# A change to a kernel

A Trainium2 kernel in Tile for eight cores. Each change is traced through the code before it is run; then its result is given, and at the end why.

## The inputs

From the reference program:

~~~python
kernel_name = 'mk_conv_preact_d2_conv_nhwc1024_r4_c8eeff'
~~~

The reference program's inputs, by name, type and shape, before any split over the cores:

~~~text
x: bfloat16 [32, 16, 16, 256]
L0_conv_Wq: bfloat16 [256, 256]
L0_conv_Wk: bfloat16 [256, 256]
L0_conv_Wv: bfloat16 [256, 256]
L0_conv_bv: bfloat16 [256]
L0_conv_Wo: bfloat16 [256, 256]
L0_conv_bo: bfloat16 [256]
L0_conv_logit_scale: bfloat16 [16, 1, 1]
L0_conv_cpb_w1: bfloat16 [128, 2]
L0_conv_cpb_b1: bfloat16 [128]
L0_conv_cpb_w2: bfloat16 [16, 128]
L1_conv_w_qkv0: bfloat16 [256, 768]
L1_conv_w_out0: bfloat16 [256, 256]
L1_conv_w_qkv1: bfloat16 [256, 768]
L1_conv_w_out1: bfloat16 [256, 256]
~~~

## The kernel

This version passes the check below.

~~~python
import math
from contextlib import ExitStack
import numpy as np
import ml_dtypes
from concourse.kernels.custom_comms.operand import get_peer_info
from concourse.libnrt import ArmIdentity
from concourse import mybir
import concourse.bass as bass
F32 = mybir.dt.float32
BF = mybir.dt.bfloat16
AF = mybir.ActivationFunctionType
ALU = mybir.AluOpType
NI = 4
SKEW = 3
P2P = (2, 3)
NODE = 128
PAS = {a.logical: a.pa for a in (ArmIdentity(i, n=NODE) for i in range(NODE))}
SAFE = 4.0
def input_shard_spec():
    return {"x": (("core_a", "core_b", "hbm"), None, None, None)}
def _consts():
    p = np.arange(128)
    cols = {}
    parts = []
    n = 0
    def add(name, a):
        nonlocal n
        full = np.zeros((128, a.shape[1]), np.float32)
        full[: a.shape[0]] = a
        cols[name] = (n, a.shape[1])
        n += a.shape[1]
        parts.append(full)
    q = np.arange(128)
    w, r, c = q // 64, (q // 8) % 8, q % 8
    src = r * 16 + (8 * w + c + 4) % 16
    P1 = np.zeros((128, 128))
    P1[src, q] = 1
    add("P1", P1)
    add("ident", np.eye(128))
    add("P2", P1.T)
    ss = np.zeros((128, 2, 32))
    for ch in range(2):
        for j in range(32):
            ss[:, ch, j] = (j % 16) == ch * 8 + p // 16
    add("ss", ss.reshape(128, 64))
    bd = ((p[:, None] % 32) // 16 == np.arange(32)[None, :] // 16) / 16.0
    add("bd", bd)
    vm = np.zeros((128, 2, 256))
    for s in range(2):
        vm[:, s, :] = (((p // 16) % 2) == s)[:, None]
    add("vm", vm.reshape(128, 512))
    m = np.zeros((16, 16), np.int32)
    cnt = 0
    for hs in ((0, -8), (-8, -4), (-4, None)):
        for ws in ((0, -8), (-8, -4), (-4, None)):
            m[hs[0] : hs[1], ws[0] : ws[1]] = cnt
            cnt += 1
    m = m.reshape(2, 8, 2, 8).transpose(0, 2, 1, 3).reshape(2, 2, 64)
    wm = np.zeros((2, 64, 2, 64))
    for t in range(2):
        for ww in range(2):
            wm[ww, :, t, :] = m[t, ww][:, None] == m[t, ww][None, :]
    add("wm", wm.reshape(128, 128))
    bi = np.zeros((64, 2, 2, 128))
    hc = p // 16
    for ch in range(2):
        for par in range(2):
            for j in range(32):
                bi[j, ch, par] = (hc + ch * 8 == j % 16) & (hc % 2 == par)
        for j in range(16):
            bi[32 + j, ch, 0] = hc + ch * 8 == j
    add("bi", bi.reshape(64, 512))
    add("one2", np.ones((2, 128)))
    qd = ((q // 8) % 8 // 4) * 2 + (q % 8) // 4
    ga = np.zeros((128, 128))
    for g in range(4):
        for ww in range(2):
            ga[32 * g + 8 * ww] = w == ww
            for k in range(4):
                ga[32 * g + 8 * ww + 1 + k] = (w == ww) & (qd == k)
    add("ga", ga)
    cb = np.concatenate(parts, 1).astype(ml_dtypes.bfloat16)
    grp = (p[:, None] // 8 == p[None, :] // 8).astype(np.float32)
    G = grp / 8.0
    v = np.arange(7, -8, -1, dtype=np.float32) / 7 * 8.0
    f = np.sign(v) * np.log2(np.abs(v) + 1.0) / 3.0
    f = np.broadcast_to(f, (128, 15))
    mk = np.zeros((128, 4))
    for k in range(2):
        mk[:, k] = (p // 16) % 2 == k
        mk[:, 2 + k] = (p // 32) % 2 == k
    cf = np.concatenate([G, mk], 1).astype(np.float32)
    f = np.array(f, np.float32)
    pen = np.zeros((128, 2, 4, 64))
    qd = qd[:64]
    for t in range(2):
        for ww in range(2):
            for k in range(4):
                ok = wm[ww, np.argmax(qd == k), t, :]
                for g in range(4):
                    pen[32 * g + 8 * ww + 1 + k, t] = (ok - 1) * 4096.0
    pen = pen.reshape(128, 512).astype(ml_dtypes.bfloat16)
    return cb, cols, cf, pen, f
def kernel(tc, ins, outs):
    nc = tc.nc
    out = outs[0]
    x = ins["x"]
    cb_np, cols, cf_np, pen_np, f_np = _consts()
    cb_d = nc.inline_tensor(cb_np, name="cb_tab")
    cf_d = nc.inline_tensor(cf_np, name="cf_tab")
    f_d = nc.inline_tensor(f_np, name="f_tab")
    pen_d = nc.inline_tensor(pen_np, name="pen_tab")
    with ExitStack() as es:
        const = es.enter_context(tc.sbuf_pool(name="const", bufs=1))
        big = es.enter_context(tc.sbuf_pool(name="big", bufs=1))
        wk = es.enter_context(tc.sbuf_pool(name="wk", bufs=1))
        sm = es.enter_context(tc.sbuf_pool(name="sm", bufs=8))
        ps = es.enter_context(tc.psum_pool(name="ps", bufs=4))
        pS = es.enter_context(tc.psum_pool(name="pS", bufs=1))
        x_sb = const.tile([128, NI, 2, 256], BF, name="x_sb")
        cb = const.tile([128, cb_np.shape[1]], BF, name="cb")
        cf = const.tile([128, cf_np.shape[1]], F32, name="cf")
        w4 = const.tile([128, 4, 2, 256], BF, name="w4")
        xf = x.rearrange("b h w c -> (h w) b c")
        def ld_x(eng, dst, b0, b1, part):
            if part == 0:
                eng.dma_start(out=dst[:, b0:b1, 0, :], in_=xf[64:192, b0:b1])
            elif part == 1:
                eng.dma_start(out=dst[0:64, b0:b1, 1, :], in_=xf[192:256, b0:b1])
            else:
                eng.dma_start(out=dst[64:128, b0:b1, 1, :], in_=xf[0:64, b0:b1])
        def ld_w(eng, dst, i):
            nm_ = ["Wq", "Wk", "Wv", "Wo"][i]
            eng.dma_start(out=dst[:, i, :, :], in_=ins["L0_conv_" + nm_].rearrange("(a p) i -> p a i", p=128))
        def ld_small(engs, small):
            ls, w1, b1, w2, f15 = small
            engs[0].dma_start(out=w1[:], in_=ins["L0_conv_cpb_w1"][:, :])
            engs[1].dma_start(out=b1[:], in_=ins["L0_conv_cpb_b1"].rearrange("(p o) -> p o", o=1))
            engs[0].dma_start(out=f15[:], in_=f_d[:, :])
            engs[2].dma_start(out=ls[0:16, :], in_=ins["L0_conv_logit_scale"].rearrange("h a b -> h (a b)"))
            engs[3].dma_start(out=w2[:], in_=ins["L0_conv_cpb_w2"][:, :])
        def small_tiles(pool, tag):
            return [
                pool.tile([p, n], dt, name=nm_, tag=nm_ if tag is None else f"{tag}{nm_}")
                for p, n, nm_, dt in (
                    (16, 1, "ls", BF),
                    (128, 2, "w1", BF),
                    (128, 1, "b1", BF),
                    (16, 128, "w2", BF),
                    (128, 15, "f15", F32),
                )
            ]
        tc.mark_branch_hint_location("row_maxima", "LikelyTaken", [mybir.EngineType.PE])
        small = small_tiles(const, None)
        lsr = const.tile([1, 16], BF, name="lsr")
        bv = const.tile([128, 2], BF, name="bv")
        bo = const.tile([1, 256], BF, name="bo")
        nc.sync.dma_start(out=lsr[:], in_=ins["L0_conv_logit_scale"].rearrange("h a b -> (a b) h"))
        nc.scalar.dma_start(out=cb[:, 0:256], in_=cb_d[:, 0:256])
        ld_x(nc.sync, x_sb, 0, 1, 0)
        ld_x(nc.scalar, x_sb, 0, 1, 1)
        ld_x(nc.sync, x_sb, 0, 1, 2)
        nc.scalar.preload_act_table_set("natural_log_exp_and_others")
        ld_small([nc.gpsimd, nc.gpsimd, nc.gpsimd, nc.gpsimd], small)
        nc.gpsimd.dma_start(out=cf[:], in_=cf_d[:, :])
        ld_w(nc.sync, w4, 0)
        ld_w(nc.scalar, w4, 1)
        for i in range(3):
            ld_x(nc.sync, x_sb, 1, 2, i)
        ld_w(nc.scalar, w4, 2)
        nc.sync.dma_start(out=cb[:, 256:], in_=cb_d[:, 256:])
        for i in range(3):
            ld_x(nc.sync, x_sb, 2, NI, i)
        ld_w(nc.sync, w4, 3)
        nc.gpsimd.dma_start(out=bv[:], in_=ins["L0_conv_bv"].rearrange("(c p) -> p c", p=128))
        nc.gpsimd.dma_start(out=bo[:], in_=ins["L0_conv_bo"].rearrange("(o c) -> o c", o=1))
        wqkv = const.tile([128, 2, 2, 768], BF, name="wqkv")
        wout = const.tile([128, 2, 2, 256], BF, name="wout")
        for i in range(2):
            nc.sync.dma_start(out=wqkv[:, i, :, :], in_=ins[f"L1_conv_w_qkv{i}"].rearrange("(k p) o -> p k o", p=128))
        for i in range(2):
            nc.sync.dma_start(out=wout[:, i, :, :], in_=ins[f"L1_conv_w_out{i}"].rearrange("(k p) o -> p k o", p=128))
        class K:
            pass
        def views(cb, cf, x, w4, small):
            def C(name):
                o, n = cols[name]
                return cb[:, o : o + n]
            K.ident, K.P1, K.P2, K.bd, K.one2, K.ga = C("ident"), C("P1"), C("P2"), C("bd"), C("one2"), C("ga")
            K.ssm = C("ss").rearrange("p (c j) -> p c j", c=2)
            K.vm = C("vm").rearrange("p (s c) -> p s c", s=2)
            K.wm = C("wm").rearrange("p (t n) -> p t n", t=2)
            K.bi = C("bi").rearrange("p (c a n) -> p c a n", c=2, a=2)
            K.G1, K.mq = cf[:, 0:128], cf[:, 130:132]
            K.x, K.w4 = x, w4
            K.ls, K.w1, K.b1, K.w2, K.f15 = small
        wz = const.tile([128, 512], BF, name="wz")
        nc.vector.memset(wz[:], 0.0)
        pw = ps.tile([128, 512], F32, name="pw", tag="mm")
        for i in range(5):
            nc.tensor.matmul(pw[:], wz[:, 0:128], wz[:], start=True, stop=True)
        epsb = const.tile([128, 1], F32, name="epsb")
        nc.vector.memset(epsb[:], 1e-5)
        c40 = const.tile([128, 1], F32, name="c40")
        nc.vector.memset(c40[:], 40.0)
        marks = {}
        m8 = const.tile([128, 1], F32, name="m8")
        nc.vector.memset(m8[:], -8.0)
        lsf = const.tile([64, 1], F32, name="lsf")
        nc.vector.memset(lsf[:], 8.0 * math.log(2.0))
        nm = const.tile([128, NI, 512], BF, name="nm")
        nc.vector.memset(nm[:], 0.0)
        lmax = const.tile([1, 1], F32, name="lmax")
        nc.vector.tensor_reduce(lmax[:], lsr[:], axis=mybir.AxisListType.X, op=ALU.max)
        flag = const.tile([1, 1], mybir.dt.int32, name="flag")
        nc.vector.tensor_scalar(flag[:], lmax[:], SAFE, None, op0=ALU.is_gt)
        wT = const.tile([128, 2, 4, 256], BF, name="wT")
        def weight_T(i):
            pt = ps.tile([128, 2, 256], BF, name="pt", tag="mm")
            for k in range(2):
                for a in range(2):
                    nc.tensor.transpose(pt[:, k, a * 128 : (a + 1) * 128], K.w4[:, i, a, k * 128 : (k + 1) * 128], K.ident)
            if i % 2:
                nc.scalar.copy(wT[:, :, i, :], pt[:])
            else:
                nc.vector.tensor_copy(wT[:, :, i, :], pt[:])
        E = const.tile([128, 4, 2, 4, 64], BF, name="E")
        th = const.tile([128, 16, 64], F32, name="th")
        def log_scale():
            nc.vector.tensor_scalar(
                lsf[0:16, :], K.ls[:], math.log(100.0), 8.0 * math.log(2.0), op0=ALU.min, op1=ALU.add
            )
        def setup_sigma(loop=False):
            w1f = const.tile([128, 3], F32, name="w1f", tag="w1f")
            nc.vector.tensor_copy(w1f[:, 0:2], K.w1[:])
            nc.vector.tensor_copy(w1f[:, 2:3], K.b1[:])
            pre = const.tile([128, 15, 15], F32, name="pre", tag="pre")
            pre2 = const.tile([128, 15, 15], F32, name="pre2", tag="pre2")
            nc.vector.tensor_scalar(
                pre[:], K.f15[:].unsqueeze(2).to_broadcast([128, 15, 15]), w1f[:, 0:1], w1f[:, 2:3], op0=ALU.mult, op1=ALU.add
            )
            nc.vector.scalar_tensor_tensor(
                pre2[:], K.f15[:].unsqueeze(1).to_broadcast([128, 15, 15]), w1f[:, 1:2], pre[:], op0=ALU.mult, op1=ALU.add
            )
            hT = const.tile([128, 8, 15, 8], BF, name="hT", tag="hT")
            for cn in range(8):
                if cn % 2:
                    nc.scalar.activation(hT[:, cn], pre2[:, :, 7 - cn : 15 - cn], AF.Relu)
                else:
                    nc.vector.tensor_scalar_max(hT[:, cn], pre2[:, :, 7 - cn : 15 - cn], 0.0)
            w2p = ps.tile([128, 16], BF, name="w2p", tag="mm")
            nc.tensor.transpose(w2p[:], K.w2[:], K.ident[0:16, 0:16])
            w2T = const.tile([128, 16], BF, name="w2T", tag="w2T")
            nc.vector.tensor_copy(w2T[:], w2p[:])
            yield
            thv = th[:].rearrange("p (g c a) n -> p c g a n", g=4, c=2)
            if loop:
                with tc.For_i(0, 8, 1) as rn:
                    hs = wk.tile([128, 8, 8, 8], BF, name="hs", tag="B1")
                    nc.vector.tensor_copy(hs[:], hT[:, :, bass.ds(7 - rn, 8), :])
                    pb = ps.tile([128, 8, 16], F32, name="pb", tag="mm")
                    for cn in range(8):
                        for w in range(2):
                            nc.tensor.matmul(
                                pb[w * 64 : w * 64 + 64, cn, :],
                                hs[:, cn].rearrange("p a b -> p (a b)"),
                                w2T[:],
                                start=True,
                                stop=True,
                            )
                    for c in range(2):
                        nc.vector.tensor_scalar(
                            thv[:, c, :, :, bass.ds(rn * 8, 8)],
                            pb[:].rearrange("p n (c g a) -> p c g a n", c=2, g=4)[:, c],
                            -40.0,
                            40.0,
                            op0=ALU.max,
                            op1=ALU.add,
                        )
            for half in range(0 if loop else 2):
                pb = ps.tile([128, 32, 16], F32, name="pb", tag="mm")
                for nn in range(32):
                    n = half * 32 + nn
                    rn, cn = n // 8, n % 8
                    lt = hT[:, cn, 7 - rn : 15 - rn, :].rearrange("p a b -> p (a b)")
                    for w in range(2):
                        marks["pb"] = nc.tensor.matmul(pb[w * 64 : w * 64 + 64, nn, :], lt, w2T[:], start=True, stop=True)
                for c in range(2):
                    nc.scalar.activation(
                        thv[:, c, :, :, half * 32 : half * 32 + 32],
                        pb[:].rearrange("p n (c g a) -> p c g a n", c=2, g=4)[:, c],
                        AF.Relu,
                        bias=c40[:],
                    )
            yield
            yield
            yield
            with ExitStack() as order:
                if not loop:
                    order.enter_context(tc.issue_after(marks["a"].ins))
                for hv in [slice(0, 16)] if loop else [slice(0, 8), slice(8, 16)]:
                    thf = th[:, hv].rearrange("p h n -> p (h n)")
                    nc.scalar.activation(thf, thf, AF.Exp, scale=-1.0, bias=c40[:])
                    nc.scalar.activation(thf, thf, AF.Ln, bias=1.0)
                    nc.scalar.activation(thf, thf, AF.Exp, scale=-1.0)
        def setup_E():
            yield from setup_sigma()
            e0 = const.tile([128, 4, 4, 64], BF, name="e0")
            for hv in (slice(0, 2), slice(2, 4)):
                nc.scalar.activation(
                    e0[:, hv].rearrange("p g c n -> p (g c n)"),
                    th[:, hv.start * 4 : hv.stop * 4].rearrange("p h n -> p (h n)"),
                    AF.Exp,
                    scale=16.0,
                    bias=m8[:],
                )
                for g in range(hv.start, hv.stop):
                    for t in range(2):
                        nc.gpsimd.tensor_tensor(
                            E[:, g, t], e0[:, g], K.wm[:, t].unsqueeze(1).to_broadcast([128, 4, 64]), op=ALU.mult
                        )
            yield
        xc = const.tile([128, NI, 2, 256], F32, name="xc")
        def setup_c():
            bvb = const.tile([128, 2, 128], BF, name="bvb")
            nc.gpsimd.tensor_copy(bvb[:], bv[:].unsqueeze(2).to_broadcast([128, 2, 128]))
            cp = ps.tile([128, 256], F32, name="cp", tag="mm")
            for k in range(2):
                nc.tensor.matmul(cp[:], bvb[:, k, :], wT[:, k, 3, :], start=(k == 0), stop=False)
            nc.tensor.matmul(cp[:], K.one2[0:1, :], bo[:], start=False, stop=True)
            cs = const.tile([128, 256], F32, name="cs")
            nc.scalar.copy(cs[:], cp[:])
            for i in range(NI):
                nc.gpsimd.tensor_add(xc[:, i], x_sb[:, i], cs[:].unsqueeze(1).to_broadcast([128, 2, 256]))
        vaug = [const.tile([128, 2, 16, 17], BF, name=f"vaug{i}") for i in range(NI)]
        every = big.tile([128, NI, 8, 512], BF, name="every")
        o_all = big.tile([128, NI, 2, 256], BF, name="o_all")
        def group_norm_T(src_tok, perm, b):
            pt = ps.tile([128, 2, 256], BF, name="pt2", tag="mm")
            for k in range(2):
                for t in range(2):
                    nc.tensor.transpose(
                        pt[:, k, t * 128 : (t + 1) * 128], src_tok[:, t, k * 128 : (k + 1) * 128], perm
                    )
            xT = wk.tile([128, 2, 256], BF, name="xT", tag=f"A{b}")
            nc.vector.tensor_copy(xT[:], pt[:])
            yield
            st = sm.tile([128, 2, 6], F32, name="st")
            ag = sm.tile([128, 2, 2], F32, name="ag")
            sv = sm.tile([128, 2, 1], F32, name="sv")
            for k in range(2):
                nc.vector.bn_stats(st[:, k], xT[:, k, :])
            for k in range(2):
                nc.vector.bn_aggr(ag[:, k], st[:, k])
            nc.vector.tensor_mul(sv[:], ag[:, :, 0:1], ag[:, :, 0:1])
            nc.vector.tensor_add(ag[:, :, 1:2], ag[:, :, 1:2], sv[:])
            gp = ps.tile([128, 2, 2], F32, name="gp", tag="mm")
            with ExitStack() as order:
                if "pb" in marks:
                    order.enter_context(tc.issue_after(marks.pop("pb").ins))
                nc.tensor.matmul(gp[:].rearrange("p a b -> p (a b)"), K.G1, ag[:].rearrange("p a b -> p (a b)"), start=True, stop=True)
            yield
            mm = sm.tile([128, 2], F32, name="mm_")
            m2 = sm.tile([128, 2], F32, name="m2")
            a = sm.tile([128, 2], F32, name="a")
            nc.scalar.copy(mm[:], gp[:, :, 0])
            nc.scalar.square(m2[:], gp[:, :, 0])
            nc.vector.tensor_sub(m2[:], gp[:, :, 1], m2[:])
            nc.scalar.activation(m2[:], m2[:], AF.Ln, bias=epsb[:])
            marks["a"] = nc.scalar.activation(a[:], m2[:], AF.Exp, scale=-0.5)
            xn = wk.tile([128, 2, 256], BF, name="xn", tag=f"B{b}")
            for k in range(2):
                nc.vector.tensor_scalar(
                    xn[:, k, :], xT[:, k, :], mm[:, k : k + 1], a[:, k : k + 1], op0=ALU.subtract, op1=ALU.mult
                )
            yield
            return xn
        def values(b, xn):
            va = vaug[b]
            pv = ps.tile([128, 2, 256], F32, name="pv", tag="mm")
            for t in range(2):
                for k in range(2):
                    nc.tensor.matmul(
                        pv[:, t, :], xn[:, k, t * 128 : (t + 1) * 128], wT[:, k, 2, :], start=(k == 0), stop=(k == 1)
                    )
            nc.scalar.copy(va[:, :, :, 0:16], pv[:].rearrange("p t (h e) -> p t h e", h=16))
        def front(b, with_v, xi):
            xn = yield from group_norm_T(xi, K.P1, b)
            qk = wk.tile([128, 2, 2, 256], BF, name="qk", tag=f"F{b}")
            for i in range(2):
                pq = ps.tile([128, 2, 256], F32, name="pq", tag="mm")
                for mch in range(2):
                    for k in range(2):
                        nc.tensor.matmul(
                            pq[:, mch, :], wT[:, k, i, mch * 128 : (mch + 1) * 128], xn[:, k, :], start=(k == 0), stop=(k == 1)
                        )
                nc.scalar.copy(qk[:, i], pq[:])
            sq = wk.tile([128, 2, 2, 256], BF, name="sq", tag=f"G{b}")
            for i in range(2):
                (nc.gpsimd if with_v and b else nc.vector).tensor_mul(sq[:, i], qk[:, i], qk[:, i])
            yield
            if with_v:
                values(b, xn)
                yield
            if b == 0 and with_v:
                log_scale()
            pss = ps.tile([64, 256], F32, name="pss", tag="mm")
            for i in range(2):
                for k in range(2):
                    nc.tensor.matmul(pss[i * 32 : i * 32 + 32, :], K.ssm[:, k, :], sq[:, i, k, :], start=(k == 0), stop=(k == 1))
            r = wk.tile([64, 256], BF, name="r", tag=f"R{b}")
            rl = wk.tile([64, 256], F32, name="rl", tag=f"D{b}")
            nc.vector.tensor_scalar_max(rl[:], pss[:], 1e-24)
            nc.scalar.activation(rl[:], rl[:], AF.Ln, scale=65536.0)
            nc.scalar.activation(r[:], rl[:], AF.Exp, scale=-0.5, bias=lsf[:])
            yield
            qh = wk.tile([128, 2, 2, 256], BF, name="qh", tag=f"G{b}")
            kh = wk.tile([128, 2, 256], BF, name="kh", tag=f"C{b}")
            prk = ps.tile([128, 2, 256], F32, name="prk", tag="mm")
            for c in range(2):
                nc.tensor.matmul(prk[:, c, :], K.bi[32:48, c, 0, :], r[32:48, :], start=True, stop=True, tile_position=(32, 0))
            nc.vector.tensor_mul(kh[:], qk[:, 1], prk[:])
            for c in range(2):
                prq = ps.tile([128, 2, 256], F32, name="prq", tag="mm")
                for a in range(2):
                    nc.tensor.matmul(prq[:, a, :], K.bi[0:16, c, a, :], r[0:16, :], start=True, stop=True, tile_position=(0, 0))
                nc.vector.tensor_mul(qh[:, c], qk[:, 0, c, :].unsqueeze(1).to_broadcast([128, 2, 256]), prq[:])
            yield
            S = [pS.tile([128, 2, 2, 2, 64], F32, name=f"S{g}") for g in range(4)]
            if with_v:
                for g in range(4):
                    nc.tensor.matmul(
                        S[g][:].rearrange("p t c a n -> p (t c a n)"),
                        K.ga[g * 32 : g * 32 + 32, :],
                        nm[g * 32 : g * 32 + 32, b, :],
                        start=True,
                        stop=False,
                        tile_position=(g * 32, 0),
                    )
            for c in range(2):
                for t in range(2):
                    for w in range(2):
                        o = t * 128 + w * 64
                        for g in range(4):
                            last = nc.tensor.matmul(
                                S[g][w * 64 : w * 64 + 64, t, c],
                                kh[g * 32 : g * 32 + 32, c, o : o + 64],
                                qh[g * 32 : g * 32 + 32, c, :, o : o + 64],
                                start=not with_v,
                                stop=not with_v or c + t == 2,
                                tile_position=(g * 32, w * 64),
                            )
            if with_v and b == 0:
                marks["S"] = last
            yield
            return S
        def layer0(b):
            S = yield from front(b, True, K.x[:, b])
            va = vaug[b]
            pe = wk.tile([128, 4, 512], BF, name="pe", tag=f"I{b}")
            P = wk.tile([128, 4, 2, 2, 2, 64], BF, name="P", tag=f"H{b}")
            for g in range(4):
                nc.scalar.activation(pe[:, g], S[g][:].rearrange("p t c a n -> p (t c a n)"), AF.Exp)
                nc.vector.tensor_mul(
                    P[:, g].rearrange("p t c a n -> p (t c a n)"), pe[:, g], E[:, g].rearrange("p t c n -> p (t c n)")
                )
            yield
            osb = wk.tile([128, 2, 256], BF, name="osb", tag=f"A{b}")
            for t in range(2):
                po = ps.tile([128, 16, 17], F32, name="po", tag="mm")
                for g in range(4):
                    for c in range(2):
                        for a in range(2):
                            h = c * 8 + g * 2 + a
                            for w in range(2):
                                sl = slice(w * 64, w * 64 + 64)
                                nc.tensor.matmul(
                                    po[sl, h, :],
                                    P[sl, g, t, c, a, :],
                                    va[sl, t, h, :],
                                    start=True,
                                    stop=True,
                                    tile_position=(w * 64, w * 64),
                                )
                rec = sm.tile([128, 16, 1], F32, name="rec")
                nc.vector.reciprocal(rec[:], po[:, :, 16:17])
                nc.vector.tensor_mul(
                    osb[:, t, :].rearrange("p (h e) -> p h e", h=16), po[:, :, 0:16], rec[:].to_broadcast([128, 16, 16])
                )
            yield
            pT = ps.tile([128, 2, 256], BF, name="pT", tag="mm")
            for t in range(2):
                for k in range(2):
                    nc.tensor.transpose(pT[:, k, t * 128 : (t + 1) * 128], osb[:, t, k * 128 : (k + 1) * 128], K.P2)
            oT = wk.tile([128, 2, 256], BF, name="oT", tag=f"B{b}")
            nc.vector.tensor_copy(oT[:], pT[:])
            yield
            pz = ps.tile([128, 2, 256], F32, name="pz", tag="mm")
            for t in range(2):
                for k in range(2):
                    nc.tensor.matmul(
                        pz[:, t, :], oT[:, k, t * 128 : (t + 1) * 128], wT[:, k, 3, :], start=(k == 0), stop=(k == 1)
                    )
            x1 = wk.tile([128, 2, 256], BF, name="x1", tag=f"J{b}")
            nc.vector.tensor_add(x1[:], pz[:], xc[:, b])
            yield
            return x1
        def layer1(b, x1):
            xr = yield from group_norm_T(x1, K.ident, b)
            xcl = wk.tile([128, 2, 256], BF, name="xcl", tag=f"C{b}")
            nc.gpsimd.tensor_copy(
                xcl[:].rearrange("p k (j i) -> p k j i", j=16), xr[:].rearrange("p k (i j) -> p k j i", j=16)
            )
            order = [(1, xr), (0, xcl)]
            qm = wk.tile([128, 2, 4, 256], BF, name="qm", tag=f"F{b}")
            kv = wk.tile([128, 2, 2, 512], BF, name="kv", tag=f"G{b}")
            km = wk.tile([128, 2, 2, 8, 2, 32], BF, name="km", tag=f"I{b}")
            for br, xn in order:
                for t in range(2):
                    pk = ps.tile([128, 512], F32, name="pk", tag="mm")
                    for k in range(2):
                        nc.tensor.matmul(
                            pk[:], xn[:, k, t * 128 : (t + 1) * 128], wqkv[:, br, k, 256:768], start=(k == 0), stop=(k == 1)
                        )
                    nc.scalar.copy(kv[:, br, t, :], pk[:])
                    nc.gpsimd.tensor_mul(
                        km[:, br, t],
                        kv[:, br, t, 0:256].rearrange("p (h e) -> p h e", h=8).unsqueeze(2).to_broadcast([128, 8, 2, 32]),
                        K.vm[:, :, 0:32].unsqueeze(1).to_broadcast([128, 8, 2, 32]),
                    )
                yield
                for hh in range(2):
                    pq = ps.tile([128, 2, 256], F32, name="pq1", tag="mm")
                    for hq in range(2):
                        for k in range(2):
                            nc.tensor.matmul(
                                pq[:, hq, :], wq2[:, br, k, hh * 2 + hq, :], xn[:, k, :], start=(k == 0), stop=(k == 1)
                            )
                    for s in range(2):
                        nc.scalar.activation(
                            qm[:, br, hh * 2 : hh * 2 + 2].rearrange("p h (i s j) -> p h i s j", s=2, j=16)[:, :, :, s, :],
                            pq[:].rearrange("p h (i s j) -> p h i s j", s=2, j=16)[:, :, :, s, :],
                            AF.Copy,
                            scale=K.mq[:, s : s + 1],
                        )
                yield
            M = [pS.tile([128, 2, 2, 4, 32], F32, name=f"M{g}", tag=f"S{g}") for g in range(4)]
            for br, xn in order:
                for t in range(2):
                    for hq in range(4):
                        for hp in range(2):
                            h = hq * 2 + hp
                            for g in range(4):
                                sl = slice(g * 32, g * 32 + 32)
                                nc.tensor.matmul(
                                    M[g][hp * 64 : hp * 64 + 64, br, t, hq],
                                    km[sl, br, t, h].rearrange("p s e -> p (s e)"),
                                    kv[sl, br, t, 256 + h * 32 : 288 + h * 32],
                                    start=True,
                                    stop=True,
                                    tile_position=(g * 32, hp * 64),
                                )
                yield
            Ms = wk.tile([128, 4, 2, 2, 4, 32], BF, name="Ms", tag=f"H{b}")
            for g in range(4):
                nc.vector.tensor_mul(
                    Ms[:, g].rearrange("p b t c e -> p (b t c) e"),
                    M[g][:].rearrange("p b t c e -> p (b t c) e"),
                    K.bd.unsqueeze(1).to_broadcast([128, 16, 32]),
                )
            yield
            oTs = [None, None]
            for br, xn in order:
                pO = ps.tile([128, 2, 256], F32, name="pO", tag="mm")
                for g in range(4):
                    for t in range(2):
                        o = t * 128 + g * 32
                        for hq in range(4):
                            for hp in range(2):
                                cg = (hq % 2) * 2 + hp
                                sl = slice(hp * 64, hp * 64 + 64)
                                nc.tensor.matmul(
                                    pO[cg * 32 : cg * 32 + 32, hq // 2, o : o + 32],
                                    Ms[sl, g, br, t, hq, :],
                                    qm[sl, br, hq, o : o + 32],
                                    start=True,
                                    stop=True,
                                    tile_position=(hp * 64, cg * 32),
                                )
                oT = wk.tile([128, 2, 256], BF, name=f"oT1_{br}", tag=f"{'DA'[br]}{b}")
                if br == 0:
                    nc.scalar.copy(
                        oT[:].rearrange("p k (i j) -> p k i j", j=16), pO[:].rearrange("p k (j i) -> p k i j", j=16)
                    )
                else:
                    nc.scalar.copy(oT[:], pO[:])
                oTs[br] = oT
                yield
            py = ps.tile([128, 2, 256], F32, name="py", tag="mm")
            for t in range(2):
                for j, (br, k) in enumerate([(1, 0), (1, 1), (0, 0), (0, 1)]):
                    nc.tensor.matmul(
                        py[:, t, :], oTs[br][:, k, t * 128 : (t + 1) * 128], wout[:, br, k, :], start=(j == 0), stop=(j == 3)
                    )
                if b == NI - 1:
                    nc.vector.tensor_add(o_all[:, b, t], py[:, t], x1[:, t])
            if b < NI - 1:
                nc.vector.tensor_add(o_all[:, b], py[:], x1[:])
        def run(gen):
            while True:
                try:
                    next(gen)
                except StopIteration as e:
                    return e.value
        def row_maxima():
            cb_g = wk.tile([128, cb_np.shape[1]], BF, name="cb_g", tag="G2")
            cf_g = wk.tile([128, cf_np.shape[1]], F32, name="cf_g", tag="A2")
            x_g = wk.tile([128, NI, 2, 256], BF, name="x_g", tag="H2")
            w4_g = wk.tile([128, 2, 2, 256], BF, name="w4_g", tag="I2")
            sm_g = small_tiles(wk, "g")
            nc.sync.dma_start(out=cb_g[:], in_=cb_d[:, :])
            nc.sync.dma_start(out=cf_g[:], in_=cf_d[:, :])
            for i in range(3):
                ld_x(nc.sync, x_g, 0, NI, i)
            for i in range(2):
                ld_w(nc.sync, w4_g, i)
            ld_small([nc.sync] * 4, sm_g)
            views(cb_g, cf_g, x_g, w4_g, sm_g)
            for i in range(2):
                weight_T(i)
            run(setup_sigma(True))
            log_scale()
            pen = wk.tile([128, 512], BF, name="pen", tag="D1")
            nc.sync.dma_start(out=pen[:], in_=pen_d[:, :])
            LB = [wk.tile([128, 4, 4, 64], F32, name=f"LB{t}", tag=f"{'GH'[t]}1") for t in range(2)]
            wmb = wk.tile([128, 2, 64], F32, name="wmb", tag="J1")
            nc.vector.tensor_scalar(wmb[:], K.wm, 30000.0, -30008.0, op0=ALU.mult, op1=ALU.add)
            for t in range(2):
                for g in range(4):
                    nc.vector.scalar_tensor_tensor(
                        LB[t][:, g],
                        th[:, g * 4 : g * 4 + 4, :],
                        16.0,
                        wmb[:, t].unsqueeze(1).to_broadcast([128, 4, 64]),
                        op0=ALU.mult,
                        op1=ALU.add,
                    )
            mxz = wk.tile([128, 4, 128], BF, name="mxz", tag="F1")
            nc.vector.memset(mxz[:], 0.0)
            with tc.For_i(0, NI, 1) as b:
                xi = wk.tile([128, 2, 256], BF, name="xi", tag="J2")
                nc.vector.tensor_copy(xi[:].unsqueeze(1), x_g[:, bass.ds(b, 1)])
                S = run(front(0, False, xi))
                for g in range(4):
                    tb = wk.tile([128, 2, 4, 64], BF, name="tb", tag="A1")
                    for t in range(2):
                        nc.vector.tensor_add(tb[:, t], S[g][:, t].rearrange("p c a n -> p (c a) n"), LB[t][:, g])
                    pm = ps.tile([128, 4, 128], BF, name="pm", tag="mm")
                    for tc_ in range(4):
                        nc.tensor.transpose(
                            pm[:, tc_, :],
                            tb[:].rearrange("p t (c a) n -> p (t c) (a n)", c=2)[:, tc_, :],
                            K.ident,
                        )
                    for w in range(2):
                        nc.vector.tensor_reduce(
                            mxz[:, :, 32 * g + 8 * w : 32 * g + 8 * w + 1],
                            pm[:, :, w * 64 : w * 64 + 64],
                            axis=mybir.AxisListType.X,
                            op=ALU.max,
                        )
                pn = ps.tile([128, 4, 128], F32, name="pn", tag="mm")
                for tc_ in range(4):
                    nc.tensor.matmul(pn[:, tc_, :], mxz[:, tc_, :], K.ident, start=True, stop=True)
                nc.vector.tensor_sub(
                    nm[:, bass.ds(b, 1), :], pen[:].unsqueeze(1), pn[:].rearrange("p a n -> p (a n)").unsqueeze(1)
                )
        ov = out.rearrange("(r b) h w c -> b (h w) r c", b=NI)
        def image(b):
            x1 = yield from layer0(b)
            yield from layer1(b, x1)
            stores = [[(slice(64, 192), slice(0, 128))], [(slice(192, 256), slice(0, 64)), (slice(0, 64), slice(64, 128))]]
            ev = every[:, b].rearrange("p r (t c) -> p t r c", t=2)
            parts = [slice(0, 256), slice(256, 512)] if b == NI - 1 else [slice(0, 512)]
            sems = cc.sems[b : b + len(parts)]
            oc = o_all[:, b].rearrange("p t c -> p (t c)")
            if b in P2P:
                for arm in tc.SwitchCoreId([mybir.EngineType.Pool], n=NODE):
                    rank = arm.logical % 8
                    home = get_peer_info(arm.pa, PAS[arm.logical - rank])
                    for part, sem in zip(parts, sems):
                        cc.remote_dma(
                            every[:, b, rank, part],
                            oc[:, part],
                            remote_sem=sem,
                            pid=home.peer_pid,
                            routing_id=home.peer_routing_id,
                            dma_engine_mask=home.peer_dma_mask,
                        )
                    if rank == 0:
                        senders = [PAS[arm.logical + r] for r in range(8)]
                        inc = sum(bin(get_peer_info(pa, arm.pa).peer_dma_mask).count("1") for pa in senders)
                        for part, sem in zip(parts, sems):
                            cc.wait_inc(sem, inc, acquire=[every[:, b, :, part]])
            else:
                inc = cc.remote_dma_broadcast_einops(every[:, b], oc, remote_sem=sems[0], repeat="R p f -> S p R f")
                cc.wait_inc(sems[0], inc, acquire=[every[:, b]])
            for t in range(2):
                for rows, p in stores[t]:
                    nc.sync.dma_start(out=ov[b, rows], in_=ev[p, t])
            yield
        wq2 = const.tile([128, 2, 2, 4, 128], BF, name="wq2")
        def setup_q():
            for i in range(2):
                for k in range(2):
                    nc.gpsimd.tensor_copy(
                        wq2[:, i, k].rearrange("p c (h s e) -> p (c h) s e", h=2, s=2),
                        wqkv[:, i, k, 0:256].rearrange("p (h e) -> p h e", h=8).unsqueeze(2).to_broadcast([128, 8, 2, 32]),
                    )
        def setup():
            e = setup_E()
            next(e)
            weight_T(0)
            weight_T(1)
            weight_T(2)
            yield
            yield from e
            setup_q()
        def late_setup():
            with tc.issue_after(marks["S"].ins):
                weight_T(3)
                setup_c()
            yield
        big_scale = nc.values_load(flag[0:1, 0:1], min_val=0, max_val=1)
        with tc.If(big_scale > 0, preferred_fallthrough_block=True, label="row_maxima"):
            row_maxima()
        tc.no_sync_barrier()
        views(cb, cf, x_sb, w4, small)
        for i in range(2):
            pw = ps.tile([128, 512], F32, name="pw", tag="mm")
            nc.tensor.matmul(pw[:], wz[:, 0:128], wz[:], start=True, stop=True)
        for v in vaug:
            nc.gpsimd.memset(v[:], 1.0)
        for b in P2P:
            nc.gpsimd.memset(every[:, b], 0.0)
        with tc.collective(replica_groups=[list(range(8))], shared_outs=[every[:]], sems=NI + 1) as cc:
            first = setup()
            next(first)
            gens = [(0, image(0)), (0, first), (8, late_setup())] + [(b * SKEW, image(b)) for b in range(1, NI)]
            tick = 0
            while gens:
                for st, g in list(gens):
                    if tick >= st:
                        try:
                            next(g)
                        except StopIteration:
                            gens.remove((st, g))
                tick += 1
~~~

## The check

Each version is built for the chip and then run in the instruction-level simulator with its race detector on. The run must end, and the outputs must be finite and agree with the reference within bounds. A version can fail by a data race, a semaphore race, a deadlock, NaN or inf, wrong values, a read of memory that it has not written, or a refusal by the build. The simulator fills memory that was never written with NaN and refuses most reads of bytes that still belong to an earlier tile. Tile gives a tile its slot at its first write; tiles of one tag take their slots in the order in which the code first writes them, while other ready work may be reordered; a deadlock over slots is found when the kernel is built.

## Change 1, to the kernel above

~~~diff
--- before.py
+++ after.py
@@ -11,7 +11,7 @@
 AF = mybir.ActivationFunctionType
 ALU = mybir.AluOpType
 NI = 4
-SKEW = 3
+START = (0, 3, 6, 10)
 P2P = (2, 3)
 NODE = 128
 PAS = {a.logical: a.pa for a in (ArmIdentity(i, n=NODE) for i in range(NODE))}
@@ -209,7 +209,10 @@
         lsf = const.tile([64, 1], F32, name="lsf")
         nc.vector.memset(lsf[:], 8.0 * math.log(2.0))
         nm = const.tile([128, NI, 512], BF, name="nm")
-        nc.vector.memset(nm[:], 0.0)
+        nc.vector.memset(nm[:].bitcast(F32), 0.0)
+        every = big.tile([128, NI, 8, 512], BF, name="every")
+        for b in P2P:
+            nc.vector.memset(every[:, b].bitcast(F32), 0.0)
         lmax = const.tile([1, 1], F32, name="lmax")
         nc.vector.tensor_reduce(lmax[:], lsr[:], axis=mybir.AxisListType.X, op=ALU.max)
         flag = const.tile([1, 1], mybir.dt.int32, name="flag")
@@ -333,7 +336,6 @@
             for i in range(NI):
                 nc.gpsimd.tensor_add(xc[:, i], x_sb[:, i], cs[:].unsqueeze(1).to_broadcast([128, 2, 256]))
         vaug = [const.tile([128, 2, 16, 17], BF, name=f"vaug{i}") for i in range(NI)]
-        every = big.tile([128, NI, 8, 512], BF, name="every")
         o_all = big.tile([128, NI, 2, 256], BF, name="o_all")
         def group_norm_T(src_tok, perm, b):
             pt = ps.tile([128, 2, 256], BF, name="pt2", tag="mm")
@@ -741,12 +743,10 @@
             nc.tensor.matmul(pw[:], wz[:, 0:128], wz[:], start=True, stop=True)
         for v in vaug:
             nc.gpsimd.memset(v[:], 1.0)
-        for b in P2P:
-            nc.gpsimd.memset(every[:, b], 0.0)
         with tc.collective(replica_groups=[list(range(8))], shared_outs=[every[:]], sems=NI + 1) as cc:
             first = setup()
             next(first)
-            gens = [(0, image(0)), (0, first), (8, late_setup())] + [(b * SKEW, image(b)) for b in range(1, NI)]
+            gens = [(0, image(0)), (0, first), (8, late_setup())] + [(START[b], image(b)) for b in range(1, NI)]
             tick = 0
             while gens:
                 for st, g in list(gens):
~~~

### Trace

1. Hunks in order.
- `SKEW = 3` becomes `START = (0, 3, 6, 10)`, the image start ticks.
- `nm` is cleared through `nm[:].bitcast(F32)`. `every` (pool `big`, bufs=1) is created early, and `every[:, 2]` and `every[:, 3]` are cleared on VectorE through an F32 view.
- The old `every` allocation is dropped.
- The two GpSimd memsets of `every`, after the branch, are dropped.
- `gens` uses `START[b]` for images 1 to 3.

2. New start ticks. Sections of `image`, cut by its yields: `group_norm_T` 1–3, `sq` 4, `values` 5, `r` 6, `qh`/`kh` 7, S 8, P 9, `osb` 10, `oT` 11, `x1` 12, second norm 13–15, branches 16–19, M 20, `Ms` 21, `pO` 22–23, output and send 24. Section n of image b runs at tick START[b]+n-1. Images 0, 1 and 2 keep 0, 3, 6; only image 3 moves, from 9 to 10.

3. Do the single-slot `S0..S3` tags in `pS` now interleave badly? S is written at ticks 7, 10, 13, 17 and read at 8, 11, 14, 18. M, under the same tags, is written at 19, 22, 25, 29 and read at 20, 23, 26, 30. In order the uses are 7/8, 10/11, 13/14, 17/18, 19/20, 22/23, 25/26, 29/30. Each tile is read before the next is first written. A tight spot is image 3's S, read at 18, then image 0's M at 19. The P multiply and exp need only S, `pe`, P and E, none behind M. No cycle.

4. Could `ps` tag `mm` (4 slots) lock up under the new mix? Only `gp` crosses a yield: written in sections 2 and 14, read in 3 and 15. For image 3 these are ticks 11/12 and 23/24. Its readers, `nc.scalar.copy(mm[:], gp[:, :, 0])` and its neighbours, depend on `gp` and `sm` tiles that have eight slots. The other `mm` tiles are consumed in their own section. A later tile waiting on `gp`'s slot is not an input to those readers. Closed.

5. Do the marks still exist when used? `marks["pb"]` is set by `first` at tick 0 and popped by image 0 at tick 1. `first` reads `marks["a"]` at tick 3, before image 1 in list order, so it is image 0's from tick 2. `marks["S"]` is set at tick 7; `late_setup` begins at 8. Image 3 touches none of these before they are set, and `E` (tick 3) and `xc` (tick 8) precede its sections 9 and 12, at ticks 18 and 21. Nothing moved here.

6. Wk tags carry `{b}`, so image 3's tiles `A3`, `B3` and the rest keep their own order. No size changes and no pool grows; no space sum is needed.

7. Is the F32 view legal? `nm[:]` is [128, 4, 512] BF, viewed as [128, 4, 256]; `every[:, b]` is [128, 8, 512], viewed as [128, 8, 256]. The slice starts at byte b·8192: 16384 and 24576, multiples of 4. Even contiguous rows divide exactly. The Trainium skill's VectorE page gives the zero memset at four bytes per element as the same bytes; fp32 zero is all zero bits. Each view is of the same tile, so the later BF readers still follow it through the tile's access history.

8. Who writes `every` before its first reads? On ranks other than 0, the sync stores `out=ov[b, rows], in_=ev[p, t]` read `every[:, 2]` and `every[:, 3]`, which hold the zeros from VectorE. On rank 0 all eight senders fill `every[:, b, rank, part]`. Images 0 and 1 are filled by the broadcast and need no clear, as `for b in P2P` still says.

9. Can a peer's remote write land before the VectorE clear? Formerly the clear was on GpSimd, perhaps covered by queue order. The new clear is a tracked write to a tile named in `shared_outs=[every[:]]`, issued before `tc.collective` is entered. Tile generates cross-engine waits, so entry can wait for VectorE. `no_sync_barrier` need not supply that wait. The collective's ready-signal code is not printed, but the clear sits before entry in both places.

10. Does the earlier clear meet the branch? `row_maxima` writes `nm`, `wk` tiles, `th`, `wT` and `lsf`, never `every`. `nm` is cleared before the branch and overwritten inside it, in order. `for b in P2P` leaves a local `b`, but the generators take `b` as a parameter.

11. Pool waits for arrivals: image 0 sends at tick 23, 1 at 26, 2 at 29, 3 at 33. Image 3's Pool work in sections 16 and 18 (ticks 25, 27) is not an input to the earlier sends, and neither it nor any send reads data from a peer, so likely no core waits on a peer that waits back. Sems slices stay 0, 1, 2 and 3:5 of `NI + 1` = 5.

12. Forecast: no fault was found. The riskiest new access is the VectorE clear of `every` against remote writes, closed by `shared_outs=[every[:]]` following the tracked memset. The expected result is a pass.

Verdict before the run: it passes the check (chance of passing: 89 in 100).

### Result

The version passed the check.

## Why change 1 passed

A near version read memory that it had not written, or went out of bounds:

~~~text
concourse.bass_interp.WorkerFailure: Worker process crashed during simulation: 2 (exit code 1), 3 (exit code 1), 4 (exit code 1), 5 (exit code 1), 6 (exit code 1), 7 (exit code 1)
Worker 2 raised RuntimeError: Attempt to read data for sbuf tensor every_186 (id: 36) accessed memory that's uninitialized
(The other workers' errors are in this exception's `raised`, and on stderr.)
~~~

From that version to this one:

~~~diff
--- before.py
+++ after.py
@@ -210,5 +210,8 @@
         nc.vector.memset(lsf[:], 8.0 * math.log(2.0))
         nm = const.tile([128, NI, 512], BF, name="nm")
-        nc.vector.memset(nm[:], 0.0)
+        nc.vector.memset(nm[:].bitcast(F32), 0.0)
+        every = big.tile([128, NI, 8, 512], BF, name="every")
+        for b in P2P:
+            nc.vector.memset(every[:, b].bitcast(F32), 0.0)
         lmax = const.tile([1, 1], F32, name="lmax")
         nc.vector.tensor_reduce(lmax[:], lsr[:], axis=mybir.AxisListType.X, op=ALU.max)
@@ -334,5 +337,4 @@
                 nc.gpsimd.tensor_add(xc[:, i], x_sb[:, i], cs[:].unsqueeze(1).to_broadcast([128, 2, 256]))
         vaug = [const.tile([128, 2, 16, 17], BF, name=f"vaug{i}") for i in range(NI)]
-        every = big.tile([128, NI, 8, 512], BF, name="every")
         o_all = big.tile([128, NI, 2, 256], BF, name="o_all")
         def group_norm_T(src_tok, perm, b):
~~~

Images 2 and 3 go only to rank 0: `home` is `PAS[arm.logical - rank]`, and `cc.wait_inc` stands under `if rank == 0`. Yet every core runs `nc.sync.dma_start(out=ov[b, rows], in_=ev[p, t])`, which reads `every[:, b]`. On the other ranks no push fills those bytes, so a local clear must. This version has it: `nc.vector.memset(every[:, b].bitcast(F32), 0.0)` for b in (2, 3). It covers [128, 8, 256] words, exactly the [128, 8, 512] bf16 elements of each image, and zero has the same bits in both types. Images 0 and 1 need none, since the broadcast fills them on every core.

The near version has neither this clear nor the older GpSimd one. It allocates `every` in its former place and nothing local writes images 2 and 3. Its message names the tensor: `every_186`, "accessed memory that's uninitialized", on worker 2, with 3 to 7 also crashed. The reading instruction is not named; it is likely one of these stores. Why worker 8 is not listed is not shown.

The deciding rule comes from the check: no read of unwritten memory. The move of the clear from after the `row_maxima` branch to before it, ahead of `tc.collective`'s entry in both places, and the start of image 3 at tick 10 broke nothing in this run.

On a chip. No chip run of this version is shown, and a pass in the simulator leaves that open.

The trace in hindsight. The forecast was right. Step 8 decided it: it names the store, the ranks without arrivals and the clear that serves them. Step 11 is false in "Pool waits for arrivals": here, without `block_collective=True`, `cc.wait_inc` executes nothing; this core's later accesses of the acquired buffers wait. Step 10's list, "writes `nm`, `wk` tiles, `th`, `wT` and `lsf`", leaves out `w1f`, `pre`, `pre2`, `hT` and `w2T`, among others; its point that `every` is untouched holds. Step 2 miscounts the last sections: the `yield` after the M matmuls stands inside `for br, xn in order:`, so M takes sections 20–21, `Ms` is 22, `pO` 23–24, and output and send 25. So step 3's reads of M fall at ticks 21, 24, 27 and 31, each still before the next tile's first write, and step 11's sends fall at 24, 27, 30 and 34. The other ticks in steps 2 to 5 and 11 recount correctly. Step 9, and its repeat in step 12, rested on unprinted collective entry code; the detector reported nothing on that order in this run. Step 12 ranked the clear against remote writes first, while the near run failed on the local read of step 8.

To carry over. When a clear of a receive buffer is moved or removed, list for each rank which arrivals fill each slice, and check that every slice read on a rank without arrivals still has a local write before the read.
